# A change to a kernel

A Trainium2 kernel in raw Bass. Each change is traced through the code before it is run; then its result is given, and at the end why.

## The inputs

From the reference program:

~~~python
kernel_name = 'mk_gnn_preln_d4_gnn_r64_111ab1'
~~~

The reference program's inputs, by name, type and shape:

~~~text
x: float32 [100000, 64]
src: int32 [50000]
dst: int32 [50000]
edge_type_16: int32 [50000]
L0_gnn_weight: float32 [16, 64, 64]
L1_gnn_Wl: float32 [3, 64, 64]
L1_gnn_Wr: float32 [3, 64, 64]
L1_gnn_b: float32 [3, 64]
L2_gnn_weight1: float32 [64, 64]
L2_gnn_weight2: float32 [64, 64]
L3_gnn_Wl1: float32 [128, 64]
L3_gnn_bl1: float32 [128]
L3_gnn_Wr1: float32 [128, 64]
L3_gnn_br1: float32 [128]
L3_gnn_att1: float32 [4, 32]
L3_gnn_bias1: float32 [128]
L3_gnn_Wl2: float32 [64, 128]
L3_gnn_bl2: float32 [64]
L3_gnn_Wr2: float32 [64, 128]
L3_gnn_br2: float32 [64]
L3_gnn_att2: float32 [1, 64]
L3_gnn_bias2: float32 [64]
~~~

## The kernel

This version passes the check below. Parts that the changes do not touch are left out, as marked.

~~~python
from contextlib import ExitStack
import numpy as np
import concourse.bass as bass
from concourse import mybir
ALU = mybir.AluOpType
ACT = mybir.ActivationFunctionType
F32 = mybir.dt.float32
F16 = mybir.dt.float16
I32 = mybir.dt.int32
AX_X = mybir.AxisListType.X
P = 128
N = 100000
E = 50000
D = 64
D2 = 2 * D
C = 28
CHUNKS = 14
TURNS = CHUNKS // 2
TILES = C * CHUNKS
ROWS = P * TILES
G4 = 4
GROUPS = C // G4
PC = 14
PCHUNKS = TILES // PC
# ... lines 25 to 44 left out
 MISS, SCR, CNT_C) = range(18)
IX_FT, IX_FTG, IX_LASTQ, IX_LAST, IX_OUT, IX_FT4, IX_LAST4, NEG = range(8)
class Chain:
    def __init__(self, eng, sem):
        self.eng, self.sem, self.n = eng, sem, 0
    def reset(self):
        if self.n:
            self.eng.wait_ge(self.sem, 1)
        self.eng.sem_clear(self.sem)
        self.n = 0
# ... lines 55 to 58 left out
def build_program(nc, x, src, dst, etype, w0, wl, wr, wb, w1, w2, gwl1, gbl1, gwr1, gbr1, gatt1, gbias1,
                  gwl2, gbl2, gwr2, gbr2, gatt2, gbias2, out):
    with ExitStack() as ctx:
        def sb(name, shape, dt=F32):
            return ctx.enter_context(nc.sbuf_tensor(name, shape, dt))
        def dram(name, shape, dt=F32):
# ... lines 65 to 70 left out
        states = [dram(f"states{k}", [2 * ROWS, D]) for k in range(3)] + [dram("states3", [3 * ROWS, D])]
# ... lines 72 to 86 left out
        same, tail, rest = edges("same"), edges("tail"), edges("rest")
        first_seg, last_seg, first_tail = edges("first_seg"), edges("last_seg"), edges("first_tail")
        inv_in, rs_in, rs_src, rs_dst = edges("inv_in"), edges("rs_in"), edges("rs_src"), edges("rs_dst")
        etf = edges("etf")
        tmp = edges("tmp")
        srci, dsti = edges("srci", I32), edges("dsti", I32)
# ... lines 93 to 95 left out
        G = sb("G", [P, 2, C * D])
        XB = sb("XB", [P, 2, C * D])
        HH = sb("HH", [P, 2, C * D2])
        R = sb("R", [P, 2, C * D2])
# ... lines 100 to 106 left out
        st = sb("st", [P, 4, C])
# ... lines 108 to 137 left out
        def sem(name):
            return ctx.enter_context(nc.semaphore(name))
# ... lines 140 to 149 left out
        s_rscaled = sem("second_operands_scaled")
# ... lines 151 to 155 left out
        g_flat, x_flat = (t.rearrange("p b n -> p (b n)") for t in (G[:], XB[:]))
# ... lines 157 to 171 left out
        s_ld, s_st = [sem("loaded0"), sem("loaded1")], [sem("stored0"), sem("stored1")]
        s_res = [sem("residual_loaded0"), sem("residual_loaded1")]
        s_turned, s_copied = sem("groups_transposed"), sem("transposed_copied")
# ... lines 175 to 181 stand in the diff
        s_exp, s_elu = sem("exponentials_made"), sem("elu_made")
        s_sums, s_leaky, s_scored = sem("score_sums_copied"), sem("leaky_made"), sem("groups_scored")
        s_sm = sem("softmax_step")
        s_flags, s_scaled = sem("scan_flags_made"), sem("scaled_rows_made")
        HC = D2 // 2 * C
        FEATS = R[:, 0, :].rearrange("p (f t) -> p f t", t=C)
        FLAGS = [R[:, 1, k * HC:(k + 1) * HC].rearrange("p (f t) -> p f t", t=C) for k in range(2)]
# ... lines 189 to 193 left out
        s_left = sem("left_halves_copied")
# ... lines 195 to 208 left out
        CD = C * D
        ALL = GROUPS * CHUNKS
        def edge_units(v):
            made = [("step0", v), ("back2", v - 3)], [("step1", v - 1), ("sum", v - 1), ("back1", v - 2)], [("step2", v - 2), ("back0", v - 1)]
# ... lines 213 to 235 left out
        NW = NC * D
# ... lines 237 to 245 left out
        def node_units(v):
            made = [("turn", v), ("step0", v - 1), ("step1", v - 2), ("step2", v - 3), ("back", v - 4)]
            return [(stage, w) for stage, w in made if 0 <= w < NGROUPS]
# ... lines 249 to 253 left out
        NEAR = [G[:, 0, :], G[:, 1, :], HH[:, 0, CD:], HH[:, 1, CD:]]
# ... lines 255 to 257 left out
        BANKS = 8
# ... lines 259 to 265 left out
        counts, before = {}, {}
        def plan(phase, **adds):
            for name, n in adds.items():
                before[phase, name] = counts.get(name, 0)
                counts[name] = counts.get(name, 0) + n
        plan("prep", patch=16, carry=1, ln=1)
# ... lines 272 to 281 stand in the diff
        plan("sum2", ld=2 * TURNS * 16, st=TURNS * 16, scan=CHUNKS, ready=CHUNKS, carry=1, patch=32, patched=16)
        BAR = {name: n for n, name in enumerate(["setup", "bins", "edges", "prep"])}
        for name in LAYERS:
            BAR[name] = len(BAR)
            BAR[name + " patch"] = len(BAR)
        for name in ("att1", "soft1", "sum1", "sum1 patch", "att2", "soft2", "sum2", "sum2 patch"):
            BAR[name] = len(BAR)
        AHEAD = 2
        XL = [t.rearrange("p b n -> p (b n)") for t in (G[:], XB[:])]
        def chunk(t, c, width):
            return t[:, bass.ds(c * width, width)]
        def over(ap, n):
            return ap.unsqueeze(2).broadcast_to([ap.shape[0], ap.shape[1], n])
        def cut(ap, n=D):
            return ap.rearrange("p (m n) -> p m n", n=n)
# ... lines 297 to 311 left out
        def _(sp):
# ... lines 313 to 390 left out
            for name in s_kept:
                for b in range(2):
                    sp.wait_ge(s_kept[name][b], 16 * TURNS)
# ... lines 394 to 400 left out
            def layer_streams(phase, late, stores, finished, c_of=lambda i: i):
                def load_late(i, it, b):
                    for to, of in late(c_of(i), b):
                        sp.dma_start(to, of).then_inc(s_ld[b], 16)
                def store(i, it, b):
# ... lines 406 to 408 left out
                    sp.wait_ge(s_st[b], before[phase, "st"] + 16 * len(stores(0, 0)) * (it + 1))
# ... lines 410 to 417 left out
            def products_out(phase):
                def wait(i, b):
                    sp.wait_ge(s_out, before[phase, "group"] + AHEAD + GROUPS * (i + 1))
                return wait
            def chunk_done(phase):
                def wait(i, b):
                    sp.wait_ge(s_done, before[phase, "done"] + 1 + i)
# ... lines 425 to 427 left out
            def layer_program(k, layer):
                normed = k >= 2
                kept = 1 + normed
                def right_in(i, b):
                    sp.dma_start(cut(HH[:, b, :], D2)[:, :, D:], cut(chunk(table[k], i, CD))).then_inc(s_ld[b], 16)
# ... lines 433 to 438 left out
                def stored(b, turns):
                    sp.wait_ge(s_st[b], before[layer, "st"] + 16 * kept * turns)
                def body(i, b, last_it, first=False, more=True):
                    sp.wait_ge(s_scan, before[layer, "scan"] + 1 + i)
                    sp.dma_start(chunk(total[k + 1], i, CD), R[:, b, 0:CD]).then_inc(s_tot[b], 16)
                    if normed and not first:
                        sp.wait_ge(s_done, before[layer, "done"] + i)
                        states_out(i - 1, 1 - b)
                    if more:
                        sp.wait_ge(s_copied, before[layer, "group"] + GROUPS * (i + 1))
                        right_in(i + 2, b)
                    if not normed:
                        sp.wait_ge(s_out, before[layer, "group"] + AHEAD + GROUPS * (i + 1))
# ... lines 452 to 466 left out
                if normed:
                    sp.wait_ge(s_done, before[layer, "done"] + CHUNKS)
                    states_out(CHUNKS - 1, 1)
                for b in range(2):
                    sp.wait_ge(s_tot[b], before[layer, "tot"] + 16 * (TURNS + 1))
# ... lines 472 to 477 left out
            def att1_states(i, b):
                sp.dma_start(XB[:, b, :], chunk(table[4], i * (-1) + (CHUNKS - 1), CD)).then_inc(s_ld[b], 16)
            def att1_turn(i, it, b, more=True):
                if more:
                    sp.wait_ge(s_ready, before["att1", "ready"] + 1 + i)
# ... lines 483 to 488 left out
            for b in range(2):
                att1_turn(CHUNKS - 2 + b, None, b, more=False)
                sp.wait_ge(s_st[b], before["att1", "st"] + 16 * TURNS)
            barrier()
            barrier()
            def load_sums(i, b):
                sp.dma_start(XL[b], chunk(xl1, i, 2 * CD)).then_inc(s_ld[b], 16)
            def sums(i, it, b, more=True):
                if more:
                    sp.wait_ge(s_scan, before["sum1", "scan"] + 1 + i)
                    load_sums(i + 2, b)
                sp.wait_ge(s_ready, before["sum1", "ready"] + 1 + i)
                sp.dma_start(chunk(total_g1, i, 2 * CD), HH[:, b, :]).then_inc(s_st[b], 16)
# ... lines 502 to 507 left out
            for b in range(2):
                sums(CHUNKS - 2 + b, TURNS - 1, b, more=False)
                sp.wait_ge(s_rows[b], 32 * (TURNS + 1))
                sp.wait_ge(s_st[b], before["sum1", "st"] + 16 * TURNS)
# ... lines 512 to 523 left out
            def dst_rows(i, b):
                sp.dma_start(XB[:, b, :], chunk(table_r2, CHUNKS - 1 - i, CD)).then_inc(s_ld[b], 16)
# ... lines 526 to 529 left out
            for i in range(CHUNKS):
                for j in range(4):
                    node_slot(4 * i + j)
                sp.wait_ge(s_done, before["att2", "done"] + 1 + i)
# ... lines 534 to 542 left out
            def scattered(i, b):
                sp.wait_ge(s_ready, before["sum2", "ready"] + 1 + i)
# ... lines 545 to 552 left out
        def _(pool):
            step = Chain(pool, chp)
            pool.memset(dsti[:], PAD).then_inc(s_fill, 1)
            pool.memset(srci[:], PAD).then_inc(s_fill, 1)
# ... lines 557 to 569 left out
            def gather(to, table_, idx, bound, signal):
                return pool.indirect_dma_start(to, None, table_, bass.IndirectOffsetOnAxis(ap=idx, axis=0),
                                               bounds_check=bound, oob_is_err=False).then_inc(signal, 16)
# ... lines 573 to 589 left out
            with pool.If(disorder > 0):
# ... lines 591 to 595 left out
                with pool.Fori(0, BITS) as bit:
# ... lines 597 to 611 left out
                    with pool.Fori(0, TURNS) as it:
                        for b in range(2):
# ... lines 614 to 621 left out
                            pool.wait_ge(s_place[b], bit * (TURNS * 16 * C) + it * (16 * C) + 16 * C)
# ... lines 623 to 632 left out
            for turn in range(2 * PCHUNKS):
                b, idx = turn % 2, (srci, dsti)[turn // PCHUNKS]
                if turn >= 2:
                    pool.wait_ge(s_pst[b], 16 * (turn // 2))
                for j in range(PC):
                    at = turn % PCHUNKS * PC + j
                    gather(PG[:, b, j * D:(j + 1) * D], x, idx[:, at:at + 1], N - 1, s_pg[b])
# ... lines 640 to 645 left out
            for t in range(TILES):
                gather(INFO[:, t, :], node_info, srcq[:, t:t + 1], P * LOB * HI - 1, s_infog)
            pool.wait_ge(s_infog, 16 * TILES)
            gather(PG[:, 0, 0:2], node_info, colsi[:, IX_LASTQ:IX_LASTQ + 1], P * LOB * HI - 1, s_patch)
# ... lines 650 to 653 left out
            def gathers(phase, table_, idx, free):
                for i in range(CHUNKS):
                    b = i % 2
                    if i >= 2:
# ... lines 658 to 664 stand in the diff
            at_tail, to_tail, last_tail = colsi[:, IX_FTG:IX_FTG + 1], colsi[:, IX_FT:IX_FT + 1], colsi[:, IX_LAST:IX_LAST + 1]
            to_tail4, last_tail4 = colsi[:, IX_FT4:IX_FT4 + 1], colsi[:, IX_LAST4:IX_LAST4 + 1]
            after("prep")
            gather(XB[:, 0, 0:D], by_row(resid[0]), at_tail, ROWS - 1, s_first)
            pool.wait_ge(s_fnorm, 1)
            scatter(O[:, 0, 0:D], states[0], to_tail, ROWS - 1, s_fput)
            scatter(XB[:, 0, 0:D], by_row(resid[0]), to_tail, ROWS - 1, s_fput)
            pool.wait_ge(s_fput, 32)
            for k, layer in enumerate(LAYERS):
                normed = k >= 2
                after(layer)
                gathers(layer, states[k][0:2 * ROWS, :], srcq, lambda i, it, b: pool.wait_ge(s_scan, before[layer, "scan"] - 1 + i))
                after(layer + " patch")
                gather(R[:, 0, 0:D], by_row(total[k + 1]), at_tail, ROWS - 1, s_patch)
                gather(HH[:, 0, D:D2], states[k][0:2 * ROWS, :], at_tail, ROWS - 1, s_patch)
                if normed:
                    gather(XB[:, 0, 0:D], by_row(resid[k - 2]), at_tail, ROWS - 1, s_patch)
                    pool.wait_ge(s_done, before[layer, "done"] + CHUNKS + 1)
                else:
                    pool.wait_ge(s_out, before[layer, "group"] + AHEAD + GROUPS * CHUNKS + 1)
                if k < 3:
                    scatter(O[:, 0, 0:D], states[k + 1], to_tail, ROWS - 1, s_patched)
                else:
                    scatter(O[:, 0, 0:D], states[3], to_tail4, 3 * ROWS - 1, s_patched)
                if normed:
# ... lines 690 to 696 stand in the diff
            scatter(O[:, 0, 0:D], states_l2, to_tail, ROWS - 1, s_patched)
            scatter(O[:, 0, C * D:C * D + D], by_row(table_r2), to_tail, ROWS - 1, s_patched)
            after("att2")
            gather(VB[:], by_row(table_r2), last_tail, ROWS - 1, s_patch)
            for i in range(CHUNKS):
# ... lines 702 to 704 left out
                for j in range(C):
                    gather(NEAR[i % 4][:, j * D:(j + 1) * D], states_l2, dsti[:, at + j:at + j + 1], ROWS, s_near[i % 4])
            after("sum2")
            for i in range(CHUNKS):
                b = i % 2
                pool.wait_ge(s_ready, before["sum2", "ready"] + 1 + i)
                for j in range(C):
                    scatter(O[:, b, j * D:(j + 1) * D], out, dstq[:, i * C + j:i * C + j + 1], N - 1, s_sc[b])
            after("sum2 patch")
            gather(R[:, 0, 0:D], by_row(total_g2), at_tail, ROWS - 1, s_patch)
            gather(XB[:, 0, 0:D], by_row(resid[2]), at_tail, ROWS - 1, s_patch)
# ... lines 716 to 719 left out
        def _(dve):
# ... lines 721 to 723 left out
            def col(k):
                return cols[:, k:k + 1]
# ... lines 726 to 915 left out
            def norm(x_in, h_out, n, ln, parts=P):
# ... lines 917 to 920 left out
                tt(xc, cut(x_in), over(mean, D), ALU.subtract).then_inc(s_xc, 1)
                dve.wait_ge(s_sq, ln)
                dve.tensor_reduce(var, sq, AX_X, ALU.add).then_inc(s_var, 1)
                dve.wait_ge(s_std, ln)
                step(dve.reciprocal(inv, dev))
                return dve.scalar_tensor_tensor(out=cut(h_out), in0=xc, scalar=0.0, in1=over(inv, D), op0=ALU.max, op1=ALU.mult)
            def scans(out_, in_, flags, initial, width, n=C, backward=False):
                order = slice(None, None, -1) if backward else slice(None)
                for f in range(width) if isinstance(width, int) else width:
                    last = dve.tensor_tensor_scan(out=out_[:, order, f], data0=flags[:, order], data1=in_[:, order, f],
                                                  initial=initial[:, f:f + 1], op0=ALU.mult, op1=ALU.add)
                return last
            def wait_done(phase, i):
                dve.wait_ge(s_done, before[phase, "done"] + 1 + i)
# ... lines 935 to 950 left out
            def masks(u):
                dve.wait_ge(s_at, u + 1)
                for half in range(2):
                    if u:
                        dve.wait_ge(s_mhalf, 2 * u - 1 + half)
# ... lines 956 to 960 left out
            def sum_messages(i, fs):
# ... lines 962 to 967 left out
                if fs.stop == D:
                    step(last)
                    cast(LAST[b], R[:, b, 2 * CD - D:]).then_inc(s_escan, 1)
# ... lines 971 to 973 left out
            def add_x_of_dst(i):
                dve.wait_ge(s_xd, 16 * (i + 1))
                dve.wait_ge(s_escan, i + 1)
                tt(XD, XD, R[:, i % 2, CD:], ALU.add).then_inc(s_added, 1)
# ... lines 978 to 1036 left out
            step(cast(srci[:], EE[:, 3, :]))
# ... lines 1038 to 1047 left out
            norm(XB[:, 0, 0:D], O[:, 0, 0:D], 1, before["prep", "ln"] + 1).then_inc(s_fnorm, 1)
            dve.wait_ge(s_patch, 16)
            step(ts(cols[:, SCR:SCR + 1], PG[:, 0, 0:1], 1.0, 0.0, ALU.subtract, ALU.max))
            step(cast(coli(IX_LAST), cols[:, SCR:SCR + 1]))
            step(ts(cols[:, MISS:MISS + 1], cols[:, SCR:SCR + 1], float(2 * ROWS), None, ALU.add))
            cast(coli(IX_LAST4), cols[:, MISS:MISS + 1]).then_inc(s_last, 1)
            dve.wait_ge(s_prep, 2)
            step(dve.reciprocal(rs_src[:], rs_src[:]))
            step(ts(col(SCR), col(SCR), 1.0, -1.0, ALU.min, ALU.add))
            tt(col(SCR), col(SCR), bias1c[:], ALU.max).then_inc(s_prep, 1)
            dve.wait_ge(s_carry, before["prep", "carry"] + 1)
            step(cast(cut(XC[:]), PS[:, 3, 0:D].unsqueeze(1).broadcast_to([P, C, D])))
            dve.nop().then_inc(s_prep, 1)
            barrier()
# ... lines 1062 to 1077 stand in the diff
                step(tt(XB[:, b, :], XB[:, b, :], O[:, b, 0:CD], ALU.add))
                for j in range(C):
                    last = dve.bn_stats(RSTATS[:, j, :], XB[:, b, j * D:(j + 1) * D])
                step(last)
# ... lines 1082 to 1088 left out
                dve.wait_ge(s_done, before[layer, "done"] + i)
                step(dve.reciprocal(inv, dev))
                dve.scalar_tensor_tensor(out=shift, in0=total_, scalar=-0.5, in1=inv, op0=ALU.mult, op1=ALU.mult).then_inc(s_scales, 1)
            def new_first(layer):
                o, xb = O[:, 0, 0:D], XB[:, 0, 0:D]
                step(tt(xb, xb, o, ALU.add))
                norm(xb, o, 1, before[layer, "ln"] + 1).then_inc(s_done, 1)
            for b in range(2):
# ... lines 1097 to 1118 stand in the diff
                    new_states(k, layer, i, b)
                def source_hots(i):
                    for h in range(2):
                        step(cast(HOT_AT[h], EE[:, 8:10, bass.ds(i * (2 * HOT_COLS) + (k * 2 * HOT_BATCHES + h) * HOT_COLS, HOT_COLS)]))
# ... lines 1123 to 1127 left out
                if k == 2:
                    dve.wait_ge(s_counted, 4 * HOT_BATCHES + AHEAD + 1)
                    ts(SRC_P, PS[:, 0, 0:TILES], 1.0, None, ALU.max).then_inc(s_deg, 1)
                    dve.wait_ge(s_deg, 2)
                    step.reset()
                    step(dve.reciprocal(rs_dst[:], rs_dst[:]))
# ... lines 1134 to 1144 stand in the diff
                        turn(2 * it + 2, it + 1, 0, it)
                    turn(CHUNKS - 1, TURNS - 1, 1, TURNS - 1)
                    step.reset()
# ... lines 1148 to 1163 stand in the diff
                barrier()
            def softmax(heads, X, Y, Z, at):
                pen_f, pen_b, pen = O[:, 0, 0:TILES], O[:, 0, TILES:2 * TILES], O[:, 0, 2 * TILES:3 * TILES]
                step(ts(pen_f, same[:], BIG, -BIG, ALU.mult, ALU.add))
# ... lines 1168 to 1174 left out
                row = lambda k: rowz[0:heads, k, :]
                step(cast(rowz[0:heads, 4:6, :].rearrange("h k p -> h (k p)"), PS[0:heads, 0, 0:2 * P]))
                step(dve.tensor_tensor_scan(out=row(6), data0=row(0), data1=row(4), initial=-BIG, op0=ALU.add, op1=ALU.max))
                step(dve.tensor_tensor_scan(out=row(7)[:, ::-1], data0=row(1)[:, ::-1], data1=row(5)[:, ::-1], initial=-BIG, op0=ALU.add, op1=ALU.max))
                step(dve.memset(rowz[0:heads, 4:6, :], -BIG))
                step(tt(row(4)[:, 1:], row(6)[:, 0:P - 1], row(2)[:, 1:], ALU.add))
                tt(row(5)[:, 0:P - 1], row(7)[:, 1:], row(3)[:, 0:P - 1], ALU.add).then_inc(s_sm, 1)
# ... lines 1182 to 1203 left out
            dve.wait_ge(s_patch, before["att1", "patch"] + 16)
            step(cast(HH[:, 1, D:D2], VB[:]))
            def spread(phase, i, it, b, to, initial):
                dve.wait_ge(s_ld[b], before[phase, "ld"] + 16 * (it + 1))
# ... lines 1208 to 1211 left out
            def operands1(i, it, b):
                step.reset()
                spread("att1", i, it, b, halves(b, C)[1], HH[:, 1 - b, D:D2]).then_inc(s_ready, 1)
                dve.wait_ge(s_ready, before["att1", "ready"] + 1 + i)
                step(dve.memset(col(SCR), 0.0))
            def scores1(i, it, b):
                dve.wait_ge(s_st[b], before["att1", "st"] + 16 * it)
# ... lines 1219 to 1243 left out
            def weighted(i, b, between=None):
                step.reset()
                dve.wait_ge(s_ld[b], before["sum1", "ld"] + 16 * (i // 2 + 1))
# ... lines 1247 to 1258 left out
                for h in range(2):
                    last = dve.tensor_tensor_scan(out=R[:, 0, h * HC:(h + 1) * HC], data0=FLAGS[i % 2].rearrange("p f t -> p (f t)"),
                                                  data1=PARTS[h].rearrange("p f t -> p (f t)"), initial=0.0, op0=ALU.mult, op1=ALU.add)
                    if h:
                        last.then_inc(s_scan, 1)
                    if between:
                        between(range(2, 4) if h == 0 else range(4, 6))
                if i >= 2:
                    dve.wait_ge(s_st[b], before["sum1", "st"] + 16 * (i // 2))
                dve.wait_ge(s_scan, before["sum1", "scan"] + 1 + i)
                for h in range(2):
                    last = tt(halves_of(HH[:, b, :], h), turned_of(FEATS[:, h * D:(h + 1) * D, :]), per_head(Ec, h), ALU.mult)
                last.then_inc(s_ready, 1)
                if between:
                    between(range(6, 7))
            def elu(i, b, g, n=G4):
# ... lines 1275 to 1278 left out
                dve.wait_ge(s_mult, before["sum1", "group"] + GROUPS * i + g + 1)
                dve.scalar_tensor_tensor(out=AT[:, k, 0:n * P], in0=PS[:, 4 + k, 0:n * P], scalar=bias1c[:], in1=SX[:, k, 0:n * P],
                                         op0=ALU.add, op1=ALU.max).then_inc(s_elu, 1)
            def elus(i, b):
                def some(groups):
# ... lines 1284 to 1297 left out
            dve.wait_ge(s_patch, before["sum1", "patch"] + 16)
            dve.wait_ge(s_carry, before["sum1", "carry"] + 1)
            step(tt(cut(R[:, 0, 0:D2], D2 // HEADS), cut(PS[:, 3, 0:D2], D2 // HEADS), over(tz[:, 5, :], D2 // HEADS), ALU.mult))
            tt(HH[:, 0, 0:D2], HH[:, 0, 0:D2], R[:, 0, 0:D2], ALU.add).then_inc(s_ready, 1)
            elu(CHUNKS, 0, 0, 1)
            barrier()
            dve.wait_ge(s_patch, before["att2", "patch"] + 16)
# ... lines 1305 to 1339 left out
            def scores2(i, b):
# ... lines 1341 to 1343 left out
                dve.wait_ge(s_ld[b], before["att2", "ld"] + 16 * (i // 2 + 1))
# ... lines 1345 to 1361 left out
                dve.tensor_reduce(Eb[:, 0, at], cut(two), AX_X, ALU.add).then_inc(s_done, 1)
# ... lines 1363 to 1373 left out
            def weighted2(i, it, b):
                step.reset()
                dve.wait_ge(s_ld[b], before["sum2", "ld"] + 32 * (it + 1))
                at = bass.ds(i * C, C)
                step(tt(cut(G[:, b, :]), cut(G[:, b, :]), over(Eb[:, 0, at], D), ALU.mult))
                scans(cut(R[:, b, 0:CD]), cut(G[:, b, :]), same[:, at], R[:, 1 - b, CD - D:CD], D).then_inc(s_scan, 1)
                dve.wait_ge(s_scan, before["sum2", "scan"] + 1 + i)
                result(R[:, b, 0:CD], O[:, b, 0:CD], XB[:, b, :], C, over(Ec[:, 0, at], D)).then_inc(s_ready, 1)
# ... lines 1382 to 1384 left out
            dve.wait_ge(s_patch, before["sum2", "patch"] + 32)
            dve.wait_ge(s_carry, before["sum2", "carry"] + 1)
            step(tt(R[:, 0, 0:D], R[:, 0, 0:D], PS[:, 3, 0:D], ALU.add))
            result(R[:, 0, 0:D], O[:, 0, 0:D], XB[:, 0, 0:D], 1, over(tz[:, 5, 0:1], D)).then_inc(s_sm, 1)
            barrier()
        @block.tensor
        def _(pe):
# ... lines 1392 to 1403 left out
            pe.matmul(PS[:, 3, 0:1], CARRY[:], inv_in[:, TILES - 1:TILES], start=True, stop=True).then_inc(s_trans, 1)
# ... lines 1405 to 1442 left out
            def messages(u, half):
                pe.wait_ge(s_mask, 2 * u + half + 1)
# ... lines 1445 to 1492 left out
            pe.matmul(PS[:, 5, 0:D], CARRY[:], LAST[1], start=True, stop=True).then_inc(s_ecarry, 1)
            barrier()
            pe.wait_ge(s_prep, 3)
# ... lines 1496 to 1502 stand in the diff
                for q in range(n):
                    last = pe.transpose(PS[:, 4 + k, q * P:(q + 1) * P], HH[:, b, (g * G4 + q) * D2:(g * G4 + q + 1) * D2], ident[:])
                last.then_inc(s_turned, 1)
            def multiply(phase, i, b, g, weights, bias, width, n=G4, to_bank=None, ready=None):
                k = (g + b * GROUPS) % 2
                at = before[phase, "group"] + GROUPS * i + g
                if ready is None:
                    pe.wait_ge(s_copied, before[phase, "group"] + GROUPS * i + g + 1)
                else:
                    pe.wait_ge(*ready(i, g))
                pe.wait_ge(s_out, at + 1)
                if bias is not None:
                    pe.matmul(cut(PS[:, 6 + k, 0:n * width], width), ones[:], bias.unsqueeze(1).broadcast_to([1, n, width]), start=True, stop=False, skip_group_check=True)
# ... lines 1516 to 1518 left out
                if width == D2:
                    last = pe.matmul(cut(PS[:, 6 + k, 0:n * D2], D2)[:, :, D:], ones[:], BG2[:, D:].unsqueeze(1).broadcast_to([1, n, D]), start=False,
                                     stop=True, skip_group_check=True)
                last.then_inc(s_mult, 1)
            def products(phase, *how, **more):
                def body(i, it, b):
                    for g in range(GROUPS + 2):
                        if g < GROUPS:
                            turn(phase, i, b, g, freed=more.get("ready"))
                        if g >= 2:
                            multiply(phase, i, b, g - 2, *how, **more)
                return body
            def carry(phase, width, at):
                pe.matmul(PS[:, 3, 0:width], CARRY[:], R[:, 1, at - width:at], start=True, stop=True).then_inc(s_carry, 1)
            for k, layer in enumerate(LAYERS):
# ... lines 1534 to 1545 stand in the diff
                if k == 1:
                    pe.matmul(PS[:, 0, 0:TILES], zeroh[:, 0:P], iota_h[:, 0:TILES], start=False, stop=True, skip_group_check=True).then_inc(s_counted, 1)
                barrier()
                carry(layer, D, C * D)
# ... lines 1550 to 1552 left out
            def sums1(i, b, g):
                k = (g + b * GROUPS) % 2
                at = before["att1", "group"] + GROUPS * i + g
# ... lines 1556 to 1558 left out
                for q in range(G4):
# ... lines 1560 to 1562 left out
            def scored1(i, b, g):
                k = (g + b * GROUPS) % 2
                pe.wait_ge(s_leaky, GROUPS * i + g + 1)
                for q in range(G4):
                    at = (g * G4 + q) * HEADS
                    last = pe.matmul(PS[:, 2 + b, at:at + HEADS], SX[:, k, q * P:(q + 1) * P], ATTD[:], start=True, stop=True,
# ... lines 1569 to 1575 stand in the diff
                    if 2 <= g < GROUPS + 2:
                        sums1(i, b, g - 2)
                    if g >= 3:
                        scored1(i, b, g - 3)
            paired(pe, TURNS, scores1)
# ... lines 1581 to 1594 left out
            def node_unit(stage, w):
                n, k = NODE_AT[stage, w], w % 2
                bank, half = n % BANKS, (w % 2) * NW // 2
                if n >= BANKS:
                    pe.wait_ge(s_nput, n + 1 - BANKS)
                if stage == "turn":
                    pe.wait_ge(s_nh, w + 1)
                    for q in range(4):
                        last = pe.transpose(PS[:, bank, q * NP_:(q + 1) * NP_], HN[w // 2 % 2][:, half + q * P:half + (q + 1) * P],
# ... lines 1604 to 1615 left out
            ready = lambda i, g: (s_elu, GROUPS * i + g + 1 + AHEAD)
# ... lines 1617 to 1632 left out
        def _(act):
            barrier = Barrier(act)
            act.wait_ge(s_keys, 3)
            act.activation(rs_in[:], inv_in[:], ACT.Sqrt).then_inc(s_trans, 1)
            barrier()
            barrier()
            def square(n, ln, parts=P):
                act.wait_ge(s_xc, ln)
                act.activation(SQ[0:parts, 0:n * D], XC[0:parts, 0:n * D], ACT.Square).then_inc(s_sq, 1)
            def root(n, ln, parts=P):
                act.wait_ge(s_var, ln)
                act.activation(st[0:parts, 2, 0:n], st[0:parts, 1, 0:n], ACT.Sqrt, bias=epsc[0:parts, :], scale=1.0 / D).then_inc(s_std, 1)
# ... lines 1645 to 1648 left out
            def turned(u):
# ... lines 1650 to 1653 left out
                act.copy(AT[:, u % 2, :], PS[:, u % 2, :]).then_inc(s_at, 1)
            def message_out(u):
# ... lines 1656 to 1658 left out
                act.copy(MSG[u % 2], PS[:, 4, 0:256]).then_inc(s_mcopy, 1)
            def put(stage, u):
# ... lines 1661 to 1674 left out
                act.copy(to[:, g * 256:(g + 1) * 256], of).then_inc(s_put, 1)
# ... lines 1676 to 1725 left out
            act.activation(cols[:, SCR:SCR + 1], bias1c[:], ACT.Exp).then_inc(s_prep, 1)
            barrier()
            def copy(phase, i, b, g, n=G4):
                k = (g + b * GROUPS) % 2
                at = before[phase, "group"] + GROUPS * i + g
                act.wait_ge(s_turned, at + 1)
                act.wait_ge(s_mult, at + 1)
                act.copy(AT[:, k, 0:n * P], PS[:, 4 + k, 0:n * P]).then_inc(s_copied, 1)
            def multiplied(phase, i, g):
                act.wait_ge(s_mult, before[phase, "group"] + GROUPS * i + g + 1 + AHEAD)
# ... lines 1736 to 1743 left out
            def products(phase, first, put, beside=None):
                def body(i, it, b):
                    for g in range(GROUPS + 2):
                        if g < GROUPS:
                            first(phase, i, b, g)
                        if g >= 2:
                            put(phase, i, b, g - 2)
                        if beside:
                            beside(i, g)
                return body
            for k, layer in enumerate(LAYERS):
                normed = k >= 2
                def free(i, b):
                    act.wait_ge(s_st[b], before[layer, "st"] + ((i - b) * (8 * (1 + normed)) if not isinstance(i, int) else
                                                                (i - b) // 2 * 16 * (1 + normed)))
                def scaled(i, groups):
                    b = i % 2
                    for g in groups:
                        if g == 0:
                            act.wait_ge(s_ld[b], before[layer, "ld"] + 16 * (i // 2 + 1))
                        for j in range(g * G4, (g + 1) * G4):
                            right = HH[:, b, j * D2 + D:(j + 1) * D2]
                            last = act.activation(right, right, ACT.Copy, scale=rs_dst[:, i * C + j:i * C + j + 1])
                        if g == GROUPS - 1:
                            last.then_inc(s_rscaled, 1)
# ... lines 1769 to 1786 left out
                if k == 3:
                    scaled(0, range(GROUPS))
                    for i in range(CHUNKS):
# ... lines 1790 to 1794 left out
                        products(layer, copy, put, beside)(i, i // 2, i % 2)
                    for g in range(GROUPS + 2):
                        normed_before(CHUNKS, 1, g)
                elif k == 2:
                    for i in range(CHUNKS):
                        products(layer, copy, put, (lambda i, g: normed_before(i, (i - 1) % 2, g)) if i else None)(i, i // 2, i % 2)
                    for g in range(GROUPS + 2):
                        normed_before(CHUNKS, 1, g)
                else:
                    paired(act, TURNS, products(layer, copy, put))
                barrier()
                copy(layer, CHUNKS, 0, 0, 1)
                put(layer, CHUNKS, 0, 0, 1, free=None)
                if normed:
                    norm(1, before[layer, "ln"] + 1)
                barrier()
            def score_sums(phase, i, b, g):
                k = (g + b * GROUPS) % 2
                multiplied(phase, i, g)
# ... lines 1814 to 1824 stand in the diff
                act.wait_ge(s_sm, at + 5)
                act.activation(X[:, 0:heads, :], X[:, 0:heads, :], ACT.Exp).then_inc(s_sm, 1)
            softmax(Ea, HEADS, 0)
            barrier()
            def exponential(phase, i, b, g, n=G4):
                k = (g + b * GROUPS) % 2
                act.wait_ge(s_turned, before[phase, "group"] + GROUPS * i + g + 1)
                act.wait_ge(s_elu, GROUPS * i + g + 1)
                act.activation(SX[:, k, 0:n * P], PS[:, 4 + k, 0:n * P], ACT.Exp, bias=bias1c[:]).then_inc(s_exp, 1)
            def second_operands(phase, i, b, g, n=G4, it=None):
# ... lines 1835 to 1838 left out
                rows_ = cut(PS[:, 6 + k, 0:n * D2], D2)
                act.copy(cut(O[:, b, g * 256:g * 256 + n * D]), rows_[:, :, 0:D])
                act.copy(cut(O[:, b, C * D + g * 256:C * D + g * 256 + n * D]), rows_[:, :, D:]).then_inc(s_out, 1)
            for b in range(2):
                act.sem_inc(s_rows[b], 32)
            def flags(i):
                act.wait_ge(s_flags, i + 1)
                if i >= 2:
                    act.wait_ge(s_scan, before["sum1", "scan"] + i - 1)
                act.copy(FLAGS[i % 2][:, :, 1:], same[:, i * C + 1:(i + 1) * C].unsqueeze(1).broadcast_to([P, D, C - 1])).then_inc(s_flags, 1)
# ... lines 1849 to 1864 left out
            def node_put(stage, w):
                n, k = NODE_AT[stage, w], w % 2
                bank, half = n % BANKS, (w % 2) * NW // 2
# ... lines 1868 to 1890 left out
            def rest_flags(i):
# ... lines 1892 to 1895 left out
                act.copy(REST[i % 2][:, :, 0:C - 1], rest[:, at:at + C - 1].unsqueeze(1).broadcast_to([P, D, C - 1])).then_inc(s_rest, 1)
# ... lines 1897 to 1934 left out
~~~

## The check

Each version is built for the chip and then run in the instruction-level simulator with its race detector on. The run must end, and the outputs must be finite and agree with the reference within bounds. A version can fail by a data race, a semaphore race, a deadlock, NaN or inf, wrong values, a read of memory that it has not written, or a refusal by the build. The simulator fills memory that was never written with NaN and refuses most reads of bytes that still belong to an earlier tile. The race detector takes semaphore waits and drains, with what follows from them, as order. Queue order serves between TensorE's matmuls and transposes, except in the row-tile case below; on another engine it does not order a compute instruction's write after an earlier compute instruction's read, whatever the distance. It also counts as data races, when nothing orders them, two engines on one PSUM bank and 32-partition quadrant, reads included; two matmuls from different row tiles of one tiling mode into one bank and quadrant; and two Pool instructions in which different Q7 cores both read or both write the same 16 partitions, the cores being counted from each operand's start partition. A wait on an engine's compute instruction covers its earlier compute instructions. Most reads of SBUF or PSUM bytes last written under another tensor's name are refused, padding included.

## Change 1, to the kernel above

~~~diff
--- before.py
+++ after.py
@@ -175,7 +175,7 @@
         s_mult, s_out = sem("groups_multiplied"), sem("products_copied")
         s_ready, s_done = sem("chunk_ready"), sem("chunk_done")
         s_carry = sem("carry_multiplied")
-        s_g = [sem("gathered0"), sem("gathered1")]
+        s_g = [[sem(f"gathered{b}_group{g}") for g in range(GROUPS)] for b in range(2)]
         s_scan = sem("chunk_scanned")
         s_patch, s_patched = sem("patch_rows_gathered"), sem("patch_rows_scattered")
         s_prep, s_lone = sem("prep_step"), sem("lone_xl2_stored")
@@ -272,10 +272,10 @@
         LAYERS = [f"layer{k}" for k in range(4)]
         for k, layer in enumerate(LAYERS):
             normed = k >= 2
-            plan(layer, ld=TURNS * 16, res=normed * TURNS * 16, st=(1 + normed) * TURNS * 16, tot=TURNS * 16, gath=TURNS * 16 * C,
-                 scan=CHUNKS, ready=CHUNKS + 1, group=GROUPS * CHUNKS + 1, done=(CHUNKS + 1) * normed, ln=normed, carry=1,
+            plan(layer, ld=TURNS * 16, res=normed * TURNS * 16, st=(1 + normed) * TURNS * 16, tot=TURNS * 16, gath=TURNS * 16 * G4,
+                 scan=CHUNKS, ready=GROUPS * CHUNKS + 1, group=GROUPS * CHUNKS + 1, done=(CHUNKS + 1) * normed, ln=normed, carry=1,
                  patch=(2 + normed) * 16, patched=(1 + normed) * 16)
-        plan("att1", ld=TURNS * 16, st=TURNS * 16, gath=TURNS * 16 * C, ready=CHUNKS, group=GROUPS * CHUNKS, patch=16)
+        plan("att1", ld=TURNS * 16, st=TURNS * 16, gath=TURNS * 16 * G4, ready=CHUNKS, group=GROUPS * CHUNKS, patch=16)
         plan("sum1", ld=TURNS * 16, st=TURNS * 16, scan=CHUNKS, ready=CHUNKS + 1, group=GROUPS * CHUNKS + 1, carry=1,
              patch=16, patched=32)
         plan("att2", ld=TURNS * 16, done=CHUNKS, patch=16)
@@ -658,7 +658,7 @@
                         free(i, i // 2, b)
                     at = (i if phase in LAYERS else CHUNKS - 1 - i) * C
                     for j in range(C):
-                        gather(G[:, b, j * D:(j + 1) * D], table_, idx[:, at + j:at + j + 1], table_.shape[0] - 1, s_g[b])
+                        gather(G[:, b, j * D:(j + 1) * D], table_, idx[:, at + j:at + j + 1], table_.shape[0] - 1, s_g[b][j // G4])
             def scatter(of, table_, idx, bound, signal):
                 return pool.indirect_dma_start(table_, bass.IndirectOffsetOnAxis(ap=idx, axis=0), of, None,
                                                bounds_check=bound, oob_is_err=False).then_inc(signal, 16)
@@ -690,7 +690,7 @@
                     scatter(XB[:, 0, 0:D], by_row(resid[k - 1]), to_tail, ROWS - 1, s_patched)
             after("att1")
             gather(VB[:], states[3], last_tail4, 3 * ROWS - 1, s_patch)
-            gathers("att1", states[3], srci, lambda i, it, b: pool.wait_ge(s_left, i - 1))
+            gathers("att1", states[3], srci, lambda i, it, b: pool.wait_ge(s_left, GROUPS * (i - 1)))
             after("sum1 patch")
             gather(HH[:, 0, 0:D2], by_row(total_g1, D2), at_tail, ROWS - 1, s_patch)
             pool.wait_ge(s_out, before["sum1", "group"] + AHEAD + GROUPS * CHUNKS + 1)
@@ -1062,16 +1062,20 @@
             def halves(b, n):
                 both = cut(HH[:, b, 0:n * D2], D2)
                 return both[:, :, 0:D], both[:, :, D:]
-            def per_row(array, i, first, n):
-                return over(array[:, bass.ds(i * C, C)] if n == C else col(first), D)
-            def operands(k, i, b, n):
-                r, (left, right) = cut(R[:, b, 0:n * D]), halves(b, n)
+            def operands(k, i, b, g):
+                some = slice(g * G4, (g + 1) * G4)
+                r, (left, right) = cut(R[:, b, 0:CD])[:, some], (half[:, some] for half in halves(b, C))
+                factor = over((inv_in if k < 3 else rs_in)[:, bass.ds(i * C + g * G4, G4)], D)
                 if k < 3:
-                    return tt(left, r, per_row(inv_in, i, INV_FT, n), ALU.mult)
-                step(tt(left, r, per_row(rs_in, i, RSIN_FT, n), ALU.mult))
-                if n == 1:
-                    step(tt(right, right, over(col(RSDST_FT), D), ALU.mult))
+                    return tt(left, r, factor, ALU.mult)
+                step(tt(left, r, factor, ALU.mult))
                 return tt(right, right, left, ALU.mult)
+            def first_operands(k):
+                r, (left, right) = R[:, 0, 0:D], (half[:, 0] for half in halves(0, 1))
+                if k < 3:
+                    return ts(left, r, col(INV_FT), None, ALU.mult)
+                step(ts(left, r, col(RSIN_FT), None, ALU.mult))
+                return dve.scalar_tensor_tensor(out=right, in0=right, scalar=col(RSDST_FT), in1=left, op0=ALU.mult, op1=ALU.mult)
             def new_states(k, layer, i, b):
                 total_, spread_, dev, inv, shift, diff = RLN
                 at = RNORMS + (k - 2) * CHUNKS + i
@@ -1097,22 +1101,31 @@
                 dve.sem_inc(s_tot[b], 16)
             for k, layer in enumerate(LAYERS):
                 normed = k >= 2
-                def gathered(i, it, b):
+                def rows_of(i, it, b):
                     step.reset()
                     dve.wait_ge(s_tot[b], before[layer, "tot"] + 16 * (it + 1))
                     step(dve.memset(col(SCR), 0.0))
-                    dve.wait_ge(s_g[b], before[layer, "gath"] + 16 * C * (it + 1))
-                    if k == 3:
-                        step(tt(cut(G[:, b, :]), cut(G[:, b, :]), over(rs_src[:, bass.ds(i * C, C)], D), ALU.mult))
-                    scans(cut(R[:, b, 0:CD]), cut(G[:, b, :]), same[:, bass.ds(i * C, C)], R[:, 1 - b, CD - D:CD], D).then_inc(s_scan, 1)
-                def state(i, it, b):
-                    dve.wait_ge(s_scan, before[layer, "scan"] + 1 + i)
-                    step(dve.memset(col(SCR), 0.0))
-                    if k == 3:
-                        dve.wait_ge(s_rscaled, i + 1)
-                    else:
-                        dve.wait_ge(s_ld[b], before[layer, "ld"] + 16 * (it + 1))
-                    operands(k, i, b, C).then_inc(s_ready, 1)
+                    for g in range(GROUPS):
+                        dve.wait_ge(s_g[b][g], before[layer, "gath"] + 16 * G4 * (it + 1))
+                        if k == 3:
+                            some = cut(G[:, b, g * G4 * D:(g + 1) * G4 * D])
+                            step(tt(some, some, over(rs_src[:, bass.ds(i * C + g * G4, G4)], D), ALU.mult))
+                        for j in range(g * G4, (g + 1) * G4):
+                            row_before = R[:, b, (j - 1) * D:j * D] if j else R[:, 1 - b, CD - D:CD]
+                            row = dve.scalar_tensor_tensor(out=R[:, b, j * D:(j + 1) * D], in0=row_before, scalar=same[:, bass.ds(i * C + j, 1)],
+                                                           in1=G[:, b, j * D:(j + 1) * D], op0=ALU.mult, op1=ALU.add)
+                            if j < C - 1:
+                                step(row)
+                        if g == GROUPS - 1:
+                            row.then_inc(s_scan, 1)
+                            dve.wait_ge(s_scan, before[layer, "scan"] + 1 + i)
+                        if g == 0:
+                            if k == 3:
+                                dve.wait_ge(s_rscaled, i + 1)
+                            else:
+                                dve.wait_ge(s_ld[b], before[layer, "ld"] + 16 * (it + 1))
+                            step(dve.memset(col(SCR), 0.0))
+                        operands(k, i, b, g).then_inc(s_ready, 1)
                 def finish(i, it, b):
                     dve.wait_ge(s_res[b], before[layer, "res"] + 16 * (it + 1))
                     dve.wait_ge(s_out, before[layer, "group"] + AHEAD + GROUPS * (i + 1))
@@ -1134,11 +1147,9 @@
                     step(tt(tmp[:], rs_dst[:], first_tail[:], ALU.mult))
                     step(dve.tensor_reduce(col(RSDST_FT), tmp[:], AX_X, ALU.add))
                 if normed:
-                    gathered(0, 0, 0)
-                    state(0, 0, 0)
+                    rows_of(0, 0, 0)
                     def turn(i, it, b, last_it):
-                        gathered(i, it, b)
-                        state(i, it, b)
+                        rows_of(i, it, b)
                         finish(i - 1, last_it, 1 - b)
                     with dve.Fori(0, TURNS - 1) as it:
                         turn(2 * it + 1, it, 1, it)
@@ -1148,16 +1159,15 @@
                     finish(CHUNKS - 1, TURNS - 1, 1)
                 else:
                     def turn(i, it, b):
-                        gathered(i, it, b)
-                        state(i, it, b)
                         source_hots(i)
+                        rows_of(i, it, b)
                     paired(dve, TURNS, turn)
                 step.reset()
                 barrier()
                 dve.wait_ge(s_patch, before[layer, "patch"] + 16 * (2 + normed))
                 dve.wait_ge(s_carry, before[layer, "carry"] + 1)
                 step(tt(R[:, 0, 0:D], R[:, 0, 0:D], PS[:, 3, 0:D], ALU.add))
-                operands(k, CHUNKS, 0, 1).then_inc(s_ready, 1)
+                first_operands(k).then_inc(s_ready, 1)
                 if normed:
                     dve.wait_ge(s_out, before[layer, "group"] + AHEAD + GROUPS * CHUNKS + 1)
                     new_first(layer)
@@ -1496,7 +1506,12 @@
             pe.matmul(PS[:, 3, 0:D], cols[:, SCR:SCR + 1].broadcast_to([P, P]), WG2[:, 0:D], start=True, stop=True).then_inc(s_carry, 1)
             barrier()
             def turn(phase, i, b, g, n=G4, freed=None):
-                pe.wait_ge(s_ready, before[phase, "ready"] + 1 + i)
+                if phase in LAYERS:
+                    pe.wait_ge(s_ready, before[phase, "ready"] + GROUPS * i + g + 1)
+                else:
+                    pe.wait_ge(s_ready, before[phase, "ready"] + 1 + i)
+                if phase == "att1":
+                    pe.wait_ge(s_left, GROUPS * i + g + 1)
                 if 2 <= g < GROUPS:
                     pe.wait_ge(*(freed(i, g - 2) if freed else (s_copied, before[phase, "group"] + GROUPS * i + g - 1)))
                 k = (g + b * GROUPS) % 2
@@ -1534,12 +1549,12 @@
                 how = (WD[:, k, :], BS[:, k, :], D) if k < 3 else (W12[:], None, D)
                 made = products(layer, *how)
                 def counted(i, it, b):
-                    made(i, it, b)
                     for h in range(2):
                         pe.wait_ge(s_hot2, i * 2 + (k * 2 * HOT_BATCHES + h + 1))
                         for j in range(HOT_COLS):
                             last = pe.matmul(PS[:, 0, 0:TILES], HOT_P[h][:, j, :], HOT_T[h][:, j, :], start=False, stop=False, skip_group_check=True)
                         last.then_inc(s_counted, 1)
+                    made(i, it, b)
                 if k == 0:
                     pe.matmul(PS[:, 0, 0:TILES], zeroh[:, 0:P], iota_h[:, 0:TILES], start=True, stop=False, skip_group_check=True).then_inc(s_counted, AHEAD)
                 paired(pe, TURNS, counted if k < 2 else made)
@@ -1569,7 +1584,6 @@
                                      skip_group_check=True)
                 last.then_inc(s_scored, 1)
             def scores1(i, it, b):
-                pe.wait_ge(s_left, 1 + i)
                 for g in range(GROUPS + 3):
                     if g < GROUPS:
                         turn("att1", i, b, g)
@@ -1814,11 +1828,17 @@
                 if isinstance(g, int) and g >= 2:
                     act.wait_ge(s_scored, GROUPS * i + g - 1)
                 act.activation(SX[:, k, 0:512], PS[:, k, :], ACT.Identity, bias=blc[:, 0:1]).then_inc(s_sums, 1)
-            put_scores = products("att1", copy, score_sums)
             def scores1(i, it, b):
-                act.wait_ge(s_g[b], before["att1", "gath"] + 16 * C * (it + 1))
-                act.copy(cut(HH[:, b, :], D2)[:, :, 0:D], cut(G[:, b, :])).then_inc(s_left, 1)
-                put_scores(i, it, b)
+                def left(g):
+                    act.wait_ge(s_g[b][g], before["att1", "gath"] + 16 * G4 * (it + 1))
+                    some = slice(g * G4, (g + 1) * G4)
+                    act.copy(cut(HH[:, b, :], D2)[:, some, 0:D], cut(G[:, b, :])[:, some]).then_inc(s_left, 1)
+                def first(phase, i, b, g):
+                    if g + 1 < GROUPS:
+                        left(g + 1)
+                    copy(phase, i, b, g)
+                left(0)
+                products("att1", first, score_sums)(i, it, b)
             paired(act, TURNS, scores1)
             barrier()
             def softmax(X, heads, at):
~~~

### Trace

1. Hunks in order.
- `s_g`: 2 semaphores become 2 x 7, one per buffer and group of four gathers.
- Plan: `gath` is 7·16·4 = 448 per phase, layer `ready` is 7·14+1 = 99.
- `gathers`: the signal becomes `s_g[b][j // G4]`.
- Pool in att1: frees G on `s_left >= GROUPS * (i - 1)`.
- DVE `operands` works per group; `first_operands` serves the patch row.
- DVE `gathered` and `state` merge into `rows_of`: row-by-row accumulation in R, then HH per group.
- DVE turns: normed layers call `rows_of`, and the other layers call `source_hots(i)` first.
- PE `turn`: waits `s_ready` per group in layers, and `s_left` per group in att1.
- PE `counted`: the hot matmuls into bank 0 come before `made`.
- PE att1: the chunk-wide `s_left` wait is removed.
- ACT att1: left halves are copied per group.

2. Gather counts. Each `s_g[b][g]` receives 4 gathers of 16 per chunk, so 64 per turn of its buffer and 448 in seven turns. `16 * G4 * (it + 1)` is 64 at it=0, 256 at it=3 and 448 at it=6. The next phase starts from `before` = 448. Two chunks cannot be in flight on one semaphore, because the gather of chunk i waits for chunk i-2's scan, which follows chunk i-2's waits on all seven groups. The Trainium skill warns that DMAs sharing a semaphore reveal nothing at intermediate values; here only full totals are awaited. Closed. The 12 extra semaphores count against the skill's 256, but the total cannot be formed from the printed lines.

3. att1 and G. ACT increments `s_left` seven times per chunk. Pool at i=2 waits for 7, at i=7 for 42 and at i=13 for 84, each being all groups through chunk i-2. PE's `turn` for i=13, g=6 waits for 98, the last increment. Could ACT wait for PE while PE waits for `left`? ACT issues `left(0)`, then `left(g+1)` before `copy(g)`, so `left(g)` always precedes the copy that needs `s_turned` for g. Rewriting the left half of HH[b] for chunk i follows ACT's own waits on all transposes of chunk i-2. Closed.

4. Layer `s_ready`. DVE gives 7 per chunk. PE at i=0, g=0 waits for 1; at i=6, g=3 for 46; at i=13, g=6 for 98. The patch is i=14, g=0, so 99, met by the one increment on `first_operands`. The agreement with `ready=99` is exact.

5. Accumulation in `rows_of`. Row j reads row j-1, `same` as a [P,1] scalar, and G row j. Rows 0 to 26 are wrapped in `step`, and row 27 carries `s_scan`, which is awaited before the last `operands`. Row 0 of the next chunk reads `R[:, 1 - b, CD - D:CD]`, written before that wait. Reuse of R[b] is guarded by `s_tot`. The writing of HH[b] left by group 0 comes after the `s_ld` or `s_rscaled` wait; SP's `right_in` follows `s_copied` for chunk i-2, so the old transposes are finished. Does moving the `s_rscaled` wait before `s_scan` of the same chunk deadlock? `right_in(i)` comes from SP `body(i-2)`, which needs `s_scan` of chunk i-2, not of chunk i. No cycle appears in the printed lines.

6. `first_operands`. `ts` and `scalar_tensor_tensor` use [P,1] scalars and [P,D] slices of R and HH, all fp32 in SBUF on VectorE. For k=3, left is stepped before right reads it. Legal and ordered.

7. PE `counted`. Hot matmuls use bank 0, transposes banks 4 and 5, products 6 and 7. PE now waits for `s_hot2` before the transposes; DVE also makes the hots before the rows, so both queues agree. No deadlock from the order itself.

8. Chain bookkeeping for layers 0 and 1. Old order: `gathered` opened with `step.reset()`, so each turn began by clearing the chain. New order:
```
source_hots(i)
rows_of(i, it, b)
```
`source_hots` opens with `for h in range(2):` and `step(cast(HOT_AT[h], ...))`, with no reset in front. Does `paired` unroll, making the build-time count right? ACT's `free` in layers has a branch for `not isinstance(i, int)`, while k=2 and k=3 use Python integers; so `paired` is what yields symbolic i, a runtime loop. It takes an engine, `TURNS` and `turn`, so DVE's `step` is not an argument of it. Its body is left out.

9. Running it. `Chain.n` is a Python counter fixed at build. The body of `Chain`'s call is left out; `reset` and its `n` indicate an increment per step and a wait for the new n. Take layer 1: layer 0's closing `step.reset()` and one `step(tt(R...))` leave n=1. Trip 0, b=0: the first cast raises the semaphore to 2 and the wait is for 2, which is right. `rows_of` then clears. In b=1 the hots continue from the correct n, `rows_of` clears again, then steps one memset, 27 rows and one memset: 29. Trip 1, b=0: the emitted wait for the first cast is still 2, but the semaphore already holds 29. The wait passes while the cast of HOT_AT[0] is in flight.

10. Is some other order there? HOT_AT is written by DVE and used for the hot masks in the left-out remainder of `source_hots`; the `step` around the cast exists for that reader. The Trainium skill's VectorE page says that the drain does not make a same-engine read-after-write safe. So the read of HOT_AT after the cast is unordered on trip 1. Layer 0 has the same shape with a larger starting n: several steps follow `step(cast(srci...))` in the prep part. If that n is below 29, the first wait is stale there too. If it is 29 or more, that wait asks for more than the 30 then reachable and DVE hangs; the left-out lines decide which.

11. A second effect: the `step.reset()` in `rows_of` then waits only for 1 and clears, while the increments of the hots on trip 1 may be pending. That is a semaphore race, but it comes after the unordered HOT_AT use. Normed layers are unaffected, since `rows_of` is first in their turns and resets there.

12. Weighing. Counts, group waits and buffer reuse close. The lost reset at the head of the loop body is the fault, present in layers 0 and 1 from the second trip. A data race on HOT_AT is met first; the unordered clear comes later, and a hang would need a large starting count in layer 0. The forecast is a failure by a data race.

Verdict before the run: it fails with a data race (chance of passing: 13 in 100).

### Result

The version deadlocked.

~~~text
DeadlockException: Deadlock detected!
simulate(): machine quiescent with 19 timeline(s) still parked — deadlock:
  Core 0: DVE waits for an instruction of its own.
  The program has branches, so an instruction said to be still to come may never run.
  Core 0: DVE is stuck at I-43970 (FusedRegOps, just before kernel.py:1138): dve_step (Sem101) is 30 and must be >= 37. DVE I-18102 (TensorCopy, kernel.py:1135) adds 1 on each pass of its loop, and DVE is stuck in that loop at I-43970; 1004 more instructions would add to it.
  Core 0: ACT is stuck at I-38280 (EventSemaphore, just before kernel.py:1747): groups_transposed (Sem157) is 14 and must be >= 15. PE 
~~~

## Trying a fix

Steps 8 to 10 found this. The cast at line 1135 ends at `dve_step` 30, the 29 of `rows_of` plus one, while its wait asks for 37, which implies a build-time 36 before layer 0. Thus step 10's hang branch holds. A reset must precede `source_hots(i)`. The message is cut after ACT's wait.

~~~diff
--- before.py
+++ after.py
@@ -1160,4 +1160,5 @@
                 else:
                     def turn(i, it, b):
+                        step.reset()
                         source_hots(i)
                         rows_of(i, it, b)
~~~

Every turn now clears the chain before its first cast, so trip 1 waits for 1 and not 37, and layer 1 cannot pass on a stale 29. Both resets follow stepped instructions whose increments were awaited, so the clears are ordered. The normed layers already reset first. The remaining risk is a fault that the early hang hid in layers 2 and 3 or in att1, likely in lines left out; the printed counts agree. Chance of passing: 85 in 100.

The patched version passed the check.

The pass confirms that a reset ahead of `source_hots(i)` removes the hang; the patched version was not run on a chip. It cures the fault and keeps the groupwise gathers, operands and hot order. The turns of layers 0 and 1 now clear the chain twice, since `rows_of` keeps its reset. That the increments behind both clears were awaited rests partly on `Chain`'s left-out call. The printed lines show no other place to mend.

## Why change 1 failed

Each wait that `Chain` emits holds a count fixed at build, so every pass of a runtime loop has to begin its steps from the same semaphore value as that build-time count. A reset before the first step ensures this. The rule comes from the code and the message. Before the change, `gathered` opened the turn with `step.reset()`, ahead of the hots. A chip would hang as well: the semaphore could not reach 37.

The trace in hindsight. Steps 8 and 9 found the lost reset, and their 29 is right. Step 12 went wrong: "A data race on HOT_AT is met first". It carried over step 9's example, "Take layer 1", although layer 0 runs first, and step 10 had left layer 0 open between a stale wait and a hang. The loop `for k, layer in enumerate(LAYERS)` shows the order. The starting count of layer 0 stood in no printed line, so the hang could be kept open as a rival but not proved.

Step 10's threshold is also off by one: with a start of 29 the wait is for 30, which 29 plus the cast just meets; a hang needs a start of at least 30.

The stale wait that steps 9 and 10 describe for layer 1, and step 11's clear, were not reached: the program stopped earlier.

To carry over. When a change moves stepped work ahead of the reset in a runtime loop, compare the build-time count at loop entry with the count the previous pass leaves: a higher entry count hangs, a lower one makes the wait stale. Work it for each such loop, in the order in which they execute.
